# A change to a kernel

A Trainium2 kernel in raw Bass. Each change is traced through the code before it is run; then its result is given, and at the end why.

## The inputs

From the reference program:

~~~python
kernel_name = 'mk_adaln_d1_jaxref_r8_5e3a0b'
~~~

The reference program's inputs, by name, type and shape:

~~~text
L0_attn_x: float32 [4, 1024, 128]
L0_attn_W_q: float32 [128, 128]
L0_attn_W_k: float32 [128, 128]
L0_attn_W_v: float32 [128, 128]
L0_attn_W_o: float32 [128, 128]
L0_ffn_sg: float32 [352, 128]
L0_ffn_su: float32 [352, 128]
L0_ffn_sd: float32 [128, 352]
L0_ffn_rg: float32 [7, 352, 128]
L0_ffn_ru: float32 [7, 352, 128]
L0_ffn_rd: float32 [7, 128, 352]
L0_ffn_wr: float32 [7, 128]
L0_ffn_rb: float32 [7]
L0_c: float32 [4, 128]
L0_wmod: float32 [128, 768]
~~~

## The kernel

This version passes the check below. Parts that the changes do not touch are left out, as marked.

~~~python
from contextlib import ExitStack
import numpy as np
import concourse.bass as bass
from concourse import mybir
F32 = mybir.dt.float32
BF16 = mybir.dt.bfloat16
I32 = mybir.dt.int32
F32R = mybir.dt.float32r
ALU = mybir.AluOpType
ACT = mybir.ActivationFunctionType
AX = mybir.AxisListType
B, S, D = 4, 1024, 128
NH, DK = 16, 8
HQ = 4
NG = NH // HQ
NQ = B * NG
T = 128
TB = S // T
NT = B * TB
CH = 512
NP = 3
RUNS = ((0, NP), (0, 2), (0, 1))
KR = sum(b - a for a, b in RUNS) * DK
HG = 64
KS = HG - NP
HC = HQ // 2
VW = 32
NE, NI = 7, 352
EX = NE + 1
IC = [(0, 128), (128, 128), (256, 96)]
EPS = 1e-5
SCALE = float(DK) ** -0.5
LOW = -3.0e38
CG = CH // T
DW = CH // 2
KW = S + DW
TOP = 2
GRP = 2
GB = B // GRP
GT = NT // GRP
GC = GB * S // CH
NC = GRP * GC
STG = (TOP * GB * S + NE * (T - 1)) // T
ST = GRP * STG
RW = D + 2 * NE
SB = 4
SU = 3 * SB
CST, _at = {}, 0
for _name, _w in (("before", T), ("ones", T), ("steps", GT), ("tiles", STG), ("token", NT), ("pad", RW), ("spare", ST)):
    CST[_name] = (_at, _w)
    _at += _w
CSTW = _at
def key_tile(c, k, at=None):
    q0 = max(0, k - CG * c) * T
    return c, k, q0, q0 if at is None else at
STEPS = [[key_tile(0, 0)], [key_tile(0, 2)], [key_tile(0, 1), key_tile(0, 3, 0)],
         [key_tile(1, 0)], [key_tile(1, 1)], [key_tile(1, 2)], [key_tile(1, 6)], [key_tile(1, 3)], [key_tile(1, 4)],
         [key_tile(1, 5), key_tile(1, 7, 0)]]
NS = len(STEPS)
FROM = [min(at for _, _, _, at in tiles) for tiles in STEPS]
UNTIL = [max(at + CH - q0 for _, _, q0, at in tiles) for tiles in STEPS]
CHUNK_END = [sum(tiles[0][0] <= c for tiles in STEPS) for c in range(S // CH)]
MASKED = [sum(k >= CG * c for tiles in STEPS[:s + 1] for c, k, _, _ in tiles) for s in range(NS)]
assert sorted(t[:2] for tiles in STEPS for t in tiles) == [(c, k) for c in range(S // CH) for k in range(CG * (c + 1))]
assert all(sum(CH - q0 for _, _, q0, _ in tiles) == UNTIL[s] - FROM[s] for s, tiles in enumerate(STEPS))
HEAD_BANKS = [
    [(0, 0, T, True), (2, 0, 3 * T, True)],
    [(1, 0, 2 * T, True), (5, CH, 2 * T, True)],
    [(3, 0, CH, True)],
    [(4, CH, T, True), (6, CH, 3 * T, True)],
    [(7, CH, CH, True)],
] + [[(q, 0, CH, False)] for q in range(CG, TB)]
assert TB == 2 * CG == 8 and sum(w for bank in HEAD_BANKS for _, _, w, _ in bank) == T * TB * (TB + 1) // 2
SLOTS = 3
RING = 3
PAIRED = ((7, 6), (7, 6))
SPARE_BANKS = [[(s, p) for s in range(NS) if STEPS[s][0][0] == 1 - j and FROM[s] >= DW for p in range(2)] for j in range(HC)]
DIFF_AT = {at: (2 - j, j, q) for j in range(2) for at, q in zip(SPARE_BANKS[j], PAIRED[j])}
def halves(rows):
    rows = sorted(rows, reverse=True)
    return [tuple(sorted(rows[k:k + 2])) for k in range(0, len(rows), 2)]
def whole_pieces(j, paired):
    masked = [("masked", 2 * j + g, tuple((q, k0, w) for q, k0, w, _ in bank))
              for bank in HEAD_BANKS if bank[0][3] for g in range(2)]
    return masked + [("plain", 2 * j + g, ((q, 0, CH),)) for q in range(CG, TB) if q not in paired for g in range(2)]
def left_pieces(j, paired):
    return [("left", 2 * j + g, rows) for rows in halves(paired) for g in range(2)]
def early_pieces(j, paired):
    inner, units, out = whole_pieces(j, paired), halves(paired), []
    for t, rows in enumerate(units):
        part = inner[len(inner) * t // len(units):len(inner) * (t + 1) // len(units)]
        out += [("diff", 2 * j + g, rows) for g in range(2)] + part[:2]
        out += [("left", 2 * j + g, rows) for g in range(2)] + part[2:]
    return out
def piece_cost(kind, what):
    return len(what) * (DW + 75) if kind == "left" else sum(w + 70 for _, _, w in what)
def quad_pieces(n):
    near = [(n + 1,) + x for x in left_pieces(0, PAIRED[0]) + whole_pieces(1, PAIRED[1]) + left_pieces(1, PAIRED[1])]
    far = [(n + 2,) + x for x in whole_pieces(0, PAIRED[0])]
    whole = sum(piece_cost(k, w) for _, k, _, w in near + far)
    near, far = near if n + 1 < NQ else [], far if n + 2 < NQ else []
    slots = [((x + 1) / (NS * SLOTS), x) for x in range(NS * SLOTS)]
    plan, at = [], 0
    for k, (group, kind, h, what) in enumerate(near + far):
        slot = next((x for end, x in slots if at < end * whole), NS * SLOTS - 1)
        if kind == "left" and h >= 2:
            slot = max(slot, (SPARE_BANKS[1][0][0] + 1) * SLOTS)
        if near and k == len(near) + min(1, len(far)):
            plan.append((slot, "shift", n + 1, None, None))
        plan.append((slot, kind, group, h, what))
        at += piece_cost(kind, what)
    if near and not far:
        plan.append((7 * SLOTS, "shift", n + 1, None, None))
    units = {NQ - 2: range(4), NQ - 1: range(4, 2 * (B - 1))}.get(n, ())
    if units:
        order = [("turn", units[0])]
        for u in units[1:]:
            order += [("turn", u), ("project", u - 1)]
        order.append(("project", units[-1]))
        first = 3 * SLOTS if n == NQ - 2 else 2
        plan += [(first + k * (NS * SLOTS - first - 2) // len(order), kind, n, None, u)
                 for k, (kind, u) in enumerate(order)]
    out = []
    for x in range(NS * SLOTS):
        if x == 4 * SLOTS and n:
            out.append((x, "norm", n - 1, None, 1))
        if x == 7 * SLOTS:
            out.append((x, "norm", n, None, 0))
        out += [e for e in plan if e[0] == x]
    return out
def first_pieces():
    out = [(None, kind, 0, h, what) for j in range(HC) for kind, h, what in early_pieces(j, range(CG, TB))]
    out.append((None, "shift", 0, None, None))
    early = early_pieces(0, PAIRED[0])
    return out + [(None, kind, 1, h, what) for kind, h, what in early if kind != "left"]
RING_PIECES, RING_AT = [], {}
for _n, _pieces in [("first", first_pieces())] + [(n, quad_pieces(n)) for n in range(NQ)] + [("last", [(None, "norm", NQ - 1, None, 1)])]:
    RING_AT[_n] = range(len(RING_PIECES), len(RING_PIECES) + len(_pieces))
    RING_PIECES += _pieces
RING_INDEX = {e[1:]: x for x, e in enumerate(RING_PIECES)}
BY_ACT = {kind: [x for x, e in enumerate(RING_PIECES) if e[1] == kind] for kind in ("shift", "diff")}
BY_DVE = [x for x, e in enumerate(RING_PIECES) if e[1] not in BY_ACT]
TAKEN = {x: t for which in (BY_DVE, *BY_ACT.values()) for t, x in enumerate(which)}
LEFT_OF = {(e[2], e[3], q): x for x, e in enumerate(RING_PIECES) if e[1] == "left" for q in e[4]}
ABOVE = [[(RING_PIECES[x][2], RING_PIECES[x][3], q) for q in RING_PIECES[x][4]] for x in BY_ACT["diff"]]
ABOVE += [[(n + ahead, 2 * j + g, q) for g in range(2)] for n in range(NQ) for _, (ahead, j, q) in sorted(DIFF_AT.items()) if n + ahead < NQ]
ABOVE_AT = {key: t for t, keys in enumerate(ABOVE) for key in keys}
SHIFT_STEP = {RING_PIECES[x][2]: RING_PIECES[x][0] // SLOTS for x in BY_ACT["shift"] if RING_PIECES[x][0] is not None}
LAST_MAX = {n: max(x for x, e in enumerate(RING_PIECES) if e[2] == n and e[3] is not None) for n in range(NQ)}
FIRST_MAX = {n: min(x for x, e in enumerate(RING_PIECES) if e[2] == n and e[3] is not None) for n in range(NQ)}
def adaln_block(nc, x_d, wq_d, wk_d, wv_d, wo_d, sw_g_d, sw_u_d, sw_d_d, wr_d, rb_d, c_d, wmod_d,
                cos_d, sin_d, eye_d, tri_d, cst_d, ones_d, out_d):
    qs_d = nc.dram_tensor("q_parts_scratch", [NQ, NP, DK * HQ, S], BF16, kind="Internal").ap()
    ks_d = nc.dram_tensor("k_parts_scratch", [NQ, NP, DK * HQ, KW], BF16, kind="Internal").ap()
    slot_d = nc.dram_tensor("slot_rows_scratch", [ST * T, RW], F32, kind="Internal").ap()
    y_d = nc.dram_tensor("routed_results_scratch", [TOP * B * S + ST * T, D], F32, kind="Internal").ap()
    ctx = ExitStack()
    with ctx:
        def sb(name, shape, dt=F32, at=None):
            return (at or ctx).enter_context(nc.sbuf_tensor(name, shape, dt))
        def sem(name):
            return ctx.enter_context(nc.semaphore(name))
        xs = sb("xs", [T, NT, D])
        eye = sb("eye", [128, 128])
        wo = sb("wo", [D, D])
        gate_a = sb("gate_a", [128, B, D])
        wo_gated = sb("wo_gated", [D, B, D])
        gate_b = sb("gate_b", [128, B, D])
        mod2_rows = sb("mod2_rows", [128, 2, B, D])
        cst = sb("cst", [128, CSTW])
        mod1 = sb("mod1", [D, 2, B])
        mod2 = sb("mod2", [D, 2, B])
        y_in = [None, None]
        before_y = ExitStack()
        xn = sb("xn", [T, NT, D], at=before_y)
        before_y.close()
        h2_lo = sb("h2_lo", [D, NT * T], F32R, at=before_y)
        before_y.close()
        y_in[1] = sb("y_second", [T, NT, D])
        o_quads = xn[:].rearrange("p t d -> p (t d)").rearrange("p (k n e) -> p k n e", k=TB, n=NQ)
        o_rows = xn[:].rearrange("p t d -> p (t d)").rearrange("p (k b d) -> p k b d", k=TB, b=B)
        stats = sb("stats", [T, NT, 6])
        mean = sb("mean", [T, NT])
        part_a = sb("part_a", [T, NT])
        part_b = sb("part_b", [T, NT])
        rstd = sb("rstd", [T, NT])
        rb = sb("rb", [128, NE])
        nbias = sb("nbias", [T, NT])
        oT = sb("oT", [D, 2, CH])
        wr = sb("wr", [D, NE])
        hT = sb("hT", [D, 2, CH])
        att = ExitStack()
        v_all = sb("v_all", [T, NQ, TB, HQ * DK], at=att)
        qa, ka = [None] * 3, [None] * 3
        for m in (1, 2, 0):
            qa[m] = sb(f"qa{m}", [128, HC * S], BF16, at=att)
            ka[m] = sb(f"ka{m}", [128, HC * KW], BF16, at=att)
        above = sb("above", [T, HQ, TB - CG, DW], at=att)
        kd = sb("kd", [128, 2, DW], at=att)
        sb("spare", [T, 12 * CH - T - HQ * (TB - CG) * DW - 2 * DW - 3 * HC * DW // 2], at=att)
        v4 = [sb(f"v4_{m}", [T, TB, HQ, VW], at=att) for m in range(3)]
        tri = sb("tri", [T, CH], at=att)
        rowmax = [sb(f"rowmax{m}", [T, HQ, TB], at=att) for m in range(3)]
        leftmax = [sb(f"leftmax{m}", [T, HQ, TB - CG], at=att) for m in range(3)]
        mparts = [sb(f"mparts{m}", [HQ * TB, NP, T], BF16, at=att) for m in range(3)]
        mrest = sb("mrest", [HQ * TB, T], at=att)
        mneg = sb("mneg", [HQ * TB, T], at=att)
        junk = sb("junk", [T, RING, CH], at=att)
        outT = sb("outT", [128, 2, CH], at=att)
        recip = sb("recip", [T, CG, HQ], at=att)
        pre = ExitStack()
        wq = sb("wq", [D, 2, D], at=pre)
        wk = sb("wk", [D, 2, D], at=pre)
        wv = sb("wv", [D, D], at=pre)
        c_t = sb("c_t", [D, B], at=pre)
        c_s = sb("c_s", [D, B], at=pre)
        c_b = sb("c_b", [D, B, 128], at=pre)
        wmod = sb("wmod", [D, 6, D], at=pre)
        cos = sb("cos", [128, S], at=pre)
        sin = sb("sin", [128, S], at=pre)
        rot = sb("rot", [128, 2, 2, 2, CH], at=pre)
        qk_parts = sb("qk_parts", [128, 2, 2, NP, KW], BF16, at=pre)
        pre.close()
        probs = [sb(f"probs{m}", [T, HQ, CH], at=att) for m in range(4)]
        ws_hi = sb("ws_hi", [D, 2, NI], F32R, at=att)
        ws_lo = sb("ws_lo", [D, 2, NI], F32R, at=att)
        w_raw = sb("w_raw", [D, 2, 2, NI], at=att)
        wds = sb("wds", [128, len(IC), D], at=att)
        wds_gated = sb("wds_gated", [128, B, len(IC), D], at=att)
        gtmp = outT
        att.close()
        moe = ctx
        rows = sb("rows", [T, NT, RW], at=moe)
        h2_hi = sb("h2_hi", [D, NT * T], F32R, at=before_y)
        before_y.close()
        y_in[0] = sb("y_first", [T, NT, D], at=moe)
        w_hi = sb("w_hi", [D, NE, 2, NI], F32R, at=moe)
        w_lo = sb("w_lo", [D, NE, 2, NI], F32R, at=moe)
        wd = sb("wd", [128, NE, len(IC), D], at=moe)
        logit = sb("logit", [T, NT, NE], at=moe)
        prob = sb("prob", [T, NT, NE], at=moe)
        rank = sb("rank", [T, GT, NE], at=moe)
        chosen = sb("chosen", [T, GT, NE], at=moe)
        rsum = sb("rsum", [T, GT], at=moe)
        sel = sb("sel", [T, NT, NE], at=moe)
        pick = sb("pick", [T, GT, NE], at=moe)
        tot = sb("tot", [T, GT, NE], at=moe)
        scan = sb("scan", [T, 2, GT, NE], at=moe)
        reached = sb("reached", [T, NE, GT], at=moe)
        tcount = sb("tcount", [T, NE], at=moe)
        tend = sb("tend", [T, 2, NE], at=moe)
        tbase = sb("tbase", [T, NE], at=moe)
        passed = sb("passed", [1, STG, NE], at=moe)
        expert_f = sb("expert_f", [1, STG], at=moe)
        expert = sb("expert", [1, ST], I32, at=moe)
        slot_f = sb("slot_f", [T, TOP, GT], at=moe)
        slot = sb("slot", [T, TOP, NT], I32, at=moe)
        beats = sb("beats", [T, GT, NE, NE], at=moe)
        sg = sb("sg", [128, 2, NI], at=moe)
        srow = sb("srow", [T, SB, RW], at=moe)
        s_weight = sb("s_weight", [T, ST], at=moe)
        s_dest = sb("s_dest", [T, SU], I32, at=moe)
        shared_only = ExitStack()
        sgs = sb("sgs", [128, 3, CH], at=shared_only)
        hid = sb("hid", [128, 2, len(IC), CH], at=shared_only)
        shared_only.close()
        acc = sb("acc", [T, 2, CG, D], at=moe)
        h_hi = sb("h_hi", [D, 2, T], F32R, at=moe)
        h_lo = sb("h_lo", [D, 2, T], F32R, at=moe)
        hid_s = sb("hid_s", [T, 2, NI], at=moe)
        hidT = sb("hidT", [128, 2, len(IC), T], at=moe)
        y_s = sb("y_s", [T, SB, D], at=moe)
        ps = ctx.enter_context(nc.psum_tensor("ps", [128, 8, CH], F32))
        s_c = sem("s_c")
        s_wmod = sem("s_wmod")
        s_eye = sem("s_eye")
        s_wqkv = sem("s_wqkv")
        s_rope = sem("s_rope")
        s_ones = sem("s_ones")
        s_in = sem("s_in")
        s_x = [sem(f"s_x_row{b}") for b in range(B)]
        s_link = sem("s_link")
        s_glink = sem("s_glink")
        s_csilu = sem("s_csilu")
        s_mod1ps = sem("s_mod1ps")
        s_rstd = sem("s_rstd")
        s_vzero = sem("s_vzero")
        s_gsign = sem("s_gsign")
        s_gmag = sem("s_gmag")
        s_gates = sem("s_gates")
        s_cb = sem("s_cb")
        s_modps = sem("s_modps")
        s_mod = sem("s_mod")
        s_wo = sem("s_wo")
        s_raw = sem("s_raw")
        s_var = sem("s_var")
        s_std = sem("s_std")
        s_seen_act, s_seen_pool, s_seen_dve = sem("s_seen_act"), sem("s_seen_pool"), sem("s_seen_dve")
        s_xn = sem("s_xn")
        s_tp = sem("s_tp")
        s_hT = sem("s_hT")
        s_qk = sem("s_qk")
        s_prod = sem("s_prod")
        s_sum = sem("s_sum")
        s_hi = sem("s_hi")
        s_rest = sem("s_rest")
        s_mid = sem("s_mid")
        s_v = sem("s_v")
        s_v_free = sem("s_v_free")
        s_parts = sem("s_parts")
        s_spill = [sem(f"s_spill{m}") for m in range(2)]
        s_qk_in = [sem(f"s_qk_in{m}") for m in range(3)]
        s_ring = sem("s_ring")
        s_ring_free = sem("s_ring_free")
        s_shift_free = sem("s_shift_free")
        s_above = sem("s_above")
        s_kd = sem("s_kd")
        s_kd_hi = sem("s_kd_hi")
        s_kd_rest = sem("s_kd_rest")
        s_kd_mid = sem("s_kd_mid")
        s_kd_low = sem("s_kd_low")
        s_mrest = sem("s_mrest")
        s_mid_part = sem("s_mid_part")
        s_rowmax = sem("s_rowmax")
        s_mparts = sem("s_mparts")
        s_m_in = [sem(f"s_m_in{m}") for m in range(3)]
        s_scores = sem("s_scores")
        s_exp = sem("s_exp")
        s_mask = sem("s_mask")
        s_pv = sem("s_pv")
        s_outT = sem("s_outT")
        s_v4 = sem("s_v4")
        s_ot = sem("s_ot")
        s_oT = sem("s_oT")
        s_proj = sem("s_proj")
# ... lines 336 to 393 left out
        def quad(i, r):
            return 3 * i + r
        def third(i, r):
            return i + r // 3
        def ring_bank(x):
            return 5 + x % RING
        def ring_written(eng, x):
            eng.wait_ge(s_ring, x + 1)
        def ring_taken(eng, x):
            if x >= 0:
                eng.wait_ge({"shift": s_shift_free, "diff": s_above}.get(RING_PIECES[x][1], s_ring_free), TAKEN[x] + 1)
        def quads(eng, body):
            body(0, 0)
            for n in range(1, NQ):
                body((n - 1) // 3, (n - 1) % 3 + 1)
        def slot_steps(eng, first, last, body):
            for s in range(first, last + 1):
                body(0, s)
        def tile(i, r, lag):
            t = SU * i + (r - lag)
            if isinstance(t, int) and not 0 <= t < ST:
                return None
            return t, (r - lag) % SB, SU // SB * i + (r - lag) // SB
        FIRST_PART = (slice(0, TB), slice(TB, NT))
        TURN = (5, 6)
        GROUPED = 7
        PART = (slice(0, (B - 1) * TB), slice((B - 1) * TB, NT))
        GTILES = [slice(g * GT, (g + 1) * GT) for g in range(GRP)]
        def turned(n):
            return hT[:, n % 2, :] if n % 4 < 2 else oT[:, n % 2, :]
        def needs(eng, semaphore, value):
            if not (isinstance(value, int) and value <= 0):
                eng.wait_ge(semaphore, value)
        @block.sync
        def _(sp):
# ... lines 429 to 439 left out
            def spill(b):
                for p, cut in enumerate((s_hi, s_mid, s_parts)):
                    for w, scr in enumerate((qs_d, ks_d)):
                        sp.wait_ge(cut, (b * 2 + 1) * 2 + w + 1)
                        if w:
                            sp.wait_ge((s_kd_hi, s_kd_mid, s_kd_low)[p], b + 1)
                        at = NP - 1 - p if w else p
                        dst = scr[b * NG:(b + 1) * NG, at, :, :].rearrange("g r s -> r g s")
                        sp.dma_start(dst, qk_parts[:, b % 2, w, p, 0:KW if w else S]).then_inc(s_spill[b % 2], 16)
# ... lines 449 to 462 left out
            def load_shift(i, r):
                m = r % 3
                sp.wait_ge(s_mparts, quad(i, r) + 1)
                for g in range(2):
                    for p in range(NP):
                        row = g * HG + KS + p
                        sp.dma_start(qa[m][row:row + 1, :].rearrange("o (a t) -> o a t", t=T),
                                     mparts[m][g * HC * TB:(g + 1) * HC * TB, p, :]).then_inc(s_m_in[m], 16)
            UNIT = 16 * 2 * NP
# ... lines 472 to 497 left out
            def load_expert(e):
                if e == 0:
                    sp.wait_ge(s_ws_lo, 1)
                elif e >= 2:
                    sp.wait_ge(s_wlo, e - 1)
                sp.dma_start(w_raw[:, e % 2, 0, :], sw_g_d[1 + e, :, :]).then_inc(s_wraw[e % 2], 16)
                sp.dma_start(w_raw[:, e % 2, 1, :], sw_u_d[1 + e, :, :]).then_inc(s_wraw[e % 2], 16)
# ... lines 505 to 512 left out
            def load_rows(i, r):
                at = tile(i, r, -SB - 1)
                if at:
                    t, j, times = at
                    needs(sp, s_rowT, t - SB + 1)
                    needs(sp, s_meta, t - SB + 1)
                    sp.dma_start(srow[:, j, :], slot_d[bass.ds(t * T, T), :]).then_inc(s_srow[j], 16)
# ... lines 520 to 532 left out
            def read_results(g):
                for j in range(SB):
                    sp.wait_ge(s_y_out[j], 16 * ((STG * (g + 1) + SB - 1 - j) // SB))
                for n in range(g * GC, (g + 1) * GC):
                    for k in range(TOP):
                        sp.dma_start(y_in[k][:, n * CG:(n + 1) * CG, :], yv[k, :, n * CG:(n + 1) * CG, :]).then_inc(s_y_in[n], 16)
            def store(g):
                for n in range(g * GC, (g + 1) * GC):
                    sp.wait_ge(s_res, n + 1)
                    sp.dma_start(ov[:, n * CG:(n + 1) * CG, :], xs[:, n * CG:(n + 1) * CG, :]).then_inc(s_out, 16)
# ... lines 543 to 557 left out
            def values(i, r):
                m = r % 3
                nc.gpsimd.tensor_copy(v4[m][:, :, :, 0:DK],
                                      v_all[:, bass.ds(quad(i, r), 1), :, :].rearrange("p n k (h d) -> p (n k) h d", h=HQ)
                                      ).then_inc(s_v4, 1)
# ... lines 563 to 601 left out
            def shared_weights(n):
                if n == 0:
                    pool.wait_ge(s_ws_hi, 1)
                    nc.gpsimd.tensor_tensor(ws_lo[:], w_raw[:, 0, :, :], ws_hi[:].bitcast(F32), ALU.subtract).then_inc(s_ws_lo, 1)
                else:
                    c, (i0, w) = n - 1, IC[n - 1]
                    pool.wait_ge(s_wds, 16 * len(IC))
                    nc.gpsimd.tensor_tensor(wds_gated[0:w, :, c, :], wds[0:w, c:c + 1, :].to_broadcast((w, B, D)),
                                            gate_b[0:w, :, :], ALU.mult).then_inc(s_wds_gated, 1)
            def shift_parts(n):
                part = [mparts[n % 3][:, p, :] for p in range(NP)]
                pool.wait_ge(s_shift_free, n + 1)
                nc.gpsimd.tensor_tensor(mrest[:], mneg[:], part[0], ALU.subtract).then_inc(s_mrest, 1)
                pool.wait_ge(s_mrest, n + 1)
                nc.gpsimd.tensor_copy(part[1], mrest[:]).then_inc(s_mid_part, 1)
                pool.wait_ge(s_mid_part, n + 1)
                nc.gpsimd.tensor_tensor(part[2], mrest[:], part[1], ALU.subtract).then_inc(s_mparts, 1)
                pool.wait_ge(s_mparts, n + 1)
# ... lines 620 to 641 left out
            def scatter(k, t):
                nc.gpsimd.indirect_dma_start(slot_d, bass.IndirectOffsetOnAxis(ap=slot[:, k, t:t + 1], axis=0),
                                             rows[:, t, :], None).then_inc(s_scatter[t // GT], 16)
            def modulate_rows(n):
                b, ts = n * CG // TB, slice(n * CG, (n + 1) * CG)
                pool.wait_ge(s_tp2, n + 1)
                pool.sem_inc(s_seen_pool, 1)
                nc.gpsimd.tensor_tensor(rows[:, ts, 0:D], rows[:, ts, 0:D],
                                        mod2_rows[:, 1, b:b + 1, :].to_broadcast((T, CG, D)), ALU.mult).then_inc(s_scaled, 1)
                pool.wait_ge(s_scaled, n + 1)
                pool.sem_inc(s_seen_pool, 1)
                nc.gpsimd.tensor_tensor(rows[:, ts, 0:D], rows[:, ts, 0:D],
                                        mod2_rows[:, 0, b:b + 1, :].to_broadcast((T, CG, D)), ALU.add).then_inc(s_rows, 1)
# ... lines 655 to 663 left out
            def scatter_second(n):
                k, t = n // GT, GT + n % GT
                if n % GT == 0:
                    pool.wait_ge(s_slot, TOP + k + 1)
                scatter(k, t)
# ... lines 669 to 721 left out
            def normalise1(n):
                act.wait_ge(s_rstd, 1)
                for t in range(n * CG, (n + 1) * CG):
                    last = nc.scalar.activation(xn[:, t, :], xs[:, t, :], ACT.Identity, scale=rstd[:, t:t + 1],
                                                bias=nbias[:, t:t + 1])
                last.then_inc(s_xn, 1)
            def modulate(n):
                b, u = n // 2, n % 2
                act.wait_ge(s_tp, n + 1)
                act.sem_inc(s_seen_act, 1)
                nc.scalar.activation(hT[:, u, :], ps[:, u, :], ACT.Identity, scale=mod1[:, 0, b:b + 1],
                                     bias=mod1[:, 1, b:b + 1]).then_inc(s_hT, 1)
# ... lines 734 to 764 left out
            def shift_out(n):
                x = RING_INDEX["shift", n, None, None]
                neg = ps[0:HQ * TB, ring_bank(x), 0:T]
                ring_written(act, x)
                if n:
                    act.wait_ge(s_mparts, n)
                nc.scalar.activation(mneg[:], neg, ACT.Copy, scale=-1.0)
                nc.scalar.activation(mparts[n % 3][:, 0, :], neg, ACT.Copy, scale=-1.0).then_inc(s_shift_free, 1)
            def room_above(keys):
                if keys[0][0]:
                    ring_taken(act, max(LEFT_OF[n - 1, h, q] for n, h, q in keys))
            def keep_above(x):
                _, _, n, h, rows = RING_PIECES[x]
                room_above(ABOVE[TAKEN[x]])
                ring_written(act, x)
                nc.scalar.activation(above[:, h, rows[0] - CG:rows[-1] - CG + 1, :],
                                     ps[:, ring_bank(x), 0:len(rows) * DW].rearrange("p (q w) -> p q w", w=DW), ACT.Relu).then_inc(s_above, 1)
            def keep_beside(n, s, p):
                ahead, j, q = DIFF_AT[s, p]
                if n + ahead < NQ:
                    room_above(ABOVE[ABOVE_AT[n + ahead, 2 * j, q]])
                    nc.scalar.activation(above[:, 2 * j:2 * j + 2, q - CG, :], ps[:, 2 * p:2 * p + 2, 0:DW], ACT.Relu).then_inc(s_above, 1)
            def copy_out(i, r, c):
                n = quad(i, r)
                act.wait_ge(s_pv, n * NS + CHUNK_END[c])
                if n:
                    ring_written(act, RING_INDEX["norm", n - 1, None, c])
                nc.scalar.activation(outT[:, c, :], ps[:, 4, :], ACT.Copy).then_inc(s_outT, 1)
# ... lines 793 to 819 left out
            def deviation(g):
                ts = PART[g]
                act.wait_ge(s_var2, g + 1)
                nc.scalar.activation(rstd[:, ts], rstd[:, ts], ACT.Sqrt).then_inc(s_std2, 1)
            def normalise(n):
                act.wait_ge(s_rstd2, 1 if n * CG < PART[0].stop else 2)
                for t in range(n * CG, (n + 1) * CG):
                    last = nc.scalar.activation(rows[:, t, 0:D], xs[:, t, :], ACT.Identity, scale=rstd[:, t:t + 1],
                                                bias=nbias[:, t:t + 1])
                last.then_inc(s_xn2, 1)
            def modulate2(n):
                b, u = n * CG // TB, n % 2
                act.wait_ge(s_tp2, n + 1)
                needs(act, s_lg, n - 3)
                needs(act, s_split2, n - 3)
                act.sem_inc(s_seen_act, 1)
                nc.scalar.activation(turned(n), ps[:, TURN[u], :], ACT.Identity, scale=mod2[:, 0, b:b + 1],
                                     bias=mod2[:, 1, b:b + 1]).then_inc(s_hT2, 1)
                nc.scalar.activation(h2_hi[:, n * CH:(n + 1) * CH], ps[:, TURN[u], :], ACT.Identity,
                                     scale=mod2[:, 0, b:b + 1], bias=mod2[:, 1, b:b + 1]).then_inc(s_h2_hi, 1)
            def first_part(e):
                act.wait_ge(s_wraw[e % 2], 32 * (e // 2 + 1))
                nc.scalar.activation(w_hi[:, e, :, :], w_raw[:, e % 2, :, :], ACT.Copy).then_inc(s_whi, 1)
            def exp7(g):
                act.wait_ge(s_max7, g + 1)
                nc.scalar.activation(prob[:, GTILES[g], :], logit[:, GTILES[g], :], ACT.Exp).then_inc(s_exp7, 1)
            def silu(n):
                for c, (i0, w) in enumerate(IC):
                    g = n * len(IC) + c
                    act.wait_ge(s_gu, g + 1)
                    needs(act, s_hid, g - len(IC) + 1)
                    nc.scalar.activation(sgs[0:w, c, :], ps[0:w, 2 * (g % 2), :], ACT.Silu).then_inc(s_silu, 1)
# ... lines 852 to 925 left out
        def _(dve):
            chain = [0]
            def link(ins):
                chain[0] += 1
                ins.then_inc(s_link, 1)
                dve.wait_ge(s_link, chain[0])
            V = nc.vector
            dve.sem_inc(s_prod, 2)
            dve.sem_inc(s_hT, 2)
            def tile_stats(t0, count):
                for j in range(count):
                    V.bn_stats(stats[:, bass.ds(t0 + j, 1), :].rearrange("p o s -> p (o s)"),
                               xs[:, bass.ds(t0 + j, 1), :].rearrange("p o s -> p (o s)"))
            def variance(ts, done):
                m0, q0, m1, q1 = stats[:, ts, 1], stats[:, ts, 2], stats[:, ts, 4], stats[:, ts, 5]
                link(V.drain())
                V.tensor_tensor(part_a[:, ts], m0, m1, ALU.subtract)
                V.tensor_tensor(part_b[:, ts], q0, q1, ALU.add)
                link(V.tensor_tensor(mean[:, ts], m0, m1, ALU.add))
                V.tensor_tensor(part_a[:, ts], part_a[:, ts], part_a[:, ts], ALU.mult)
                V.tensor_scalar(part_b[:, ts], part_b[:, ts], 1.0 / D, EPS, ALU.mult, ALU.add)
                link(V.tensor_scalar(mean[:, ts], mean[:, ts], 0.5, None, ALU.mult))
                V.scalar_tensor_tensor(rstd[:, ts], part_a[:, ts], 0.25, part_b[:, ts], ALU.mult, ALU.add).then_inc(done, 1)
            def scale1(g):
                ts = FIRST_PART[g]
                dve.wait_ge(s_std, g + 1)
                link(V.reciprocal(rstd[:, ts], rstd[:, ts]))
            def scale2(g):
                ts = PART[g]
                dve.wait_ge(s_std2, g + 1)
                link(V.reciprocal(rstd[:, ts], rstd[:, ts]))
                V.scalar_tensor_tensor(nbias[:, ts], mean[:, ts], -1.0, rstd[:, ts], ALU.mult, ALU.mult).then_inc(s_rstd2, 1)
# ... lines 958 to 986 left out
                def products(w):
                    dve.wait_ge(s_qk, n * 2 + w + 1)
                    if n >= 2:
                        dve.wait_ge(s_parts, (n - 2) * 2 + w + 1)
                    V.tensor_tensor(ra[w], ps[:, 2 + 2 * w, :], cos[:, cols], ALU.mult)
                    V.tensor_tensor(rb_[w], ps[:, 3 + 2 * w, :], sin[:, cols], ALU.mult).then_inc(s_prod, 1)
                def rotated(w):
                    dve.wait_ge(s_prod, n * 2 + w + 3)
                    V.tensor_tensor(ra[w], ra[w], rb_[w], ALU.add).then_inc(s_sum, 1)
                def rest(w):
                    dve.wait_ge(s_hi, n * 2 + w + 1)
                    V.tensor_tensor(rb_[w], ra[w], qk_parts[:, b % 2, w, 0, cols], ALU.subtract).then_inc(s_rest, 1)
# ... lines 999 to 1004 left out
            def masked_maxima(m, bank, h, parts):
                at = 0
                for q, k0, w in parts:
                    last = V.tensor_tensor_reduce(out=junk[:, bank - 5, at:at + w], in0=ps[:, bank, at:at + w],
                                                  in1=tri[:, CH - w:CH], scale=1.0, scalar=LOW, op0=ALU.add, op1=ALU.max,
                                                  accum_out=rowmax[m][:, h, q:q + 1])
                    at += w
                return last
            def full_max(m):
                V.tensor_tensor(rowmax[m][:, :, CG:TB], rowmax[m][:, :, CG:TB], leftmax[m][:], ALU.max).then_inc(s_rowmax, 1)
            dve.wait_ge(s_in, 16 * 5)
            def ring_item(x):
                _, kind, n, h, what = RING_PIECES[x]
                m, bank = n % 3, ring_bank(x)
                if kind in BY_ACT:
                    return
                ring_written(dve, x)
                if h is not None:
                    row = h % 2 * HC + h // 2
                    dve.sem_inc(s_seen_dve, 1)
                    if kind == "masked":
                        last = masked_maxima(m, bank, row, what)
                    elif kind == "left":
                        dve.wait_ge(s_above, max(ABOVE_AT[n, h, q] for q in what) + 1)
                        for k, q in enumerate(what):
                            cols = slice(k * DW, (k + 1) * DW)
                            last = V.tensor_tensor_reduce(out=junk[:, bank - 5, cols], in0=ps[:, bank, cols],
                                                          in1=above[:, h, q - CG, :], scale=1.0, scalar=LOW, op0=ALU.add,
                                                          op1=ALU.max, accum_out=leftmax[m][:, row, q - CG:q - CG + 1])
                    else:
                        q = what[0][0]
                        last = V.reduce_max(leftmax[m][:, row, q - CG:q - CG + 1], ps[:, bank, :], AX.X)
                    last.then_inc(s_ring_free, 1)
                    if x == LAST_MAX[n]:
                        ring_taken(dve, x)
                        full_max(m)
                elif kind == "turn":
                    V.tensor_copy(oT[:, what % 2, :], ps[:, bank, :]).then_inc(s_ring_free, 1)
                elif kind == "project":
                    xt = xs[:, what * CG:(what + 1) * CG, :]
                    V.tensor_tensor(xt, xt, ps[:, bank, :].rearrange("p (j d) -> p j d", j=CG), ALU.add).then_inc(s_ring_free, 1)
                    ring_taken(dve, x)
                    tile_stats(what * CG, CG)
                elif kind == "norm":
                    if RING_PIECES[x - 1][1] == "norm":
                        ring_taken(dve, x - 1)
                    c = what
                    src = ps[:, bank, :].rearrange("p (j h w) -> p j h w", j=CG, h=HQ)
                    V.reciprocal(recip[:], src[:, :, :, DK]).then_inc(s_link, 1)
# ... lines 1054 to 1065 left out
            def chunk(n):
                return slice(n * CG, (n + 1) * CG)
# ... lines 1068 to 1076 left out
            def second2(n):
                cols = slice(n * CH, (n + 1) * CH)
                dve.wait_ge(s_h2_hi, n + 1)
                dve.sem_inc(s_seen_dve, 1)
                V.tensor_tensor(h2_lo[:, cols], turned(n), h2_hi[:, cols].bitcast(F32), ALU.subtract).then_inc(s_split2, 1)
            def logits(n):
                dve.wait_ge(s_lg, n + 1)
                V.tensor_tensor(logit[:, chunk(n), :], ps[:, TURN[n % 2], 0:CG * NE].rearrange("p (j e) -> p j e", j=CG),
                                rb[:].unsqueeze(1).to_broadcast((T, CG, NE)), ALU.add).then_inc(s_lg_free, 1)
            def table(name, p=128):
                at, w = CST[name]
                return cst[0:p, at:at + w]
            def over(x, n):
                return x.unsqueeze(2).to_broadcast((T, GT, n))
            def softmax_shift(g):
                x = logit[:, GTILES[g], :]
                dve.wait_ge(s_lg_free, (g + 1) * GC)
                link(V.tensor_reduce(rsum[:], x, AX.X, ALU.max))
                V.tensor_tensor(x, x, over(rsum[:], NE), ALU.subtract).then_inc(s_max7, 1)
            def softmax_scale(g):
                x = prob[:, GTILES[g], :]
                dve.wait_ge(s_exp7, g + 1)
                link(V.reduce_sum(rsum[:], x, AX.X))
                link(V.reciprocal(rsum[:], rsum[:]))
                link(V.tensor_tensor(x, x, over(rsum[:], NE), ALU.mult))
# ... lines 1102 to 1117 left out
            def weights(g):
                x = prob[:, GTILES[g], :]
                link(V.tensor_tensor(x, x, sel[:, GTILES[g], :], ALU.mult))
                link(V.reduce_sum(rsum[:], x, AX.X))
                link(V.reciprocal(rsum[:], rsum[:]))
                V.tensor_tensor(rows[:, GTILES[g], D:D + NE], x, over(rsum[:], NE), ALU.mult)
                V.scalar_tensor_tensor(rows[:, GTILES[g], D + NE:RW], rank[:], float(B * S),
                                       over(table("token")[:, GTILES[g]], NE), ALU.mult, ALU.add)
            def prefix(g):
                dve.wait_ge(s_prefix, g + 1)
                total = ps[:, GROUPED, GT * NE:2 * GT * NE].rearrange("p (t e) -> p t e", t=GT)
                V.tensor_copy(tot[:], total)
                link(V.tensor_copy(scan[:, 0, :, :], total))
                cur, step = 0, 1
                while step < GT:
                    V.tensor_copy(scan[:, 1 - cur, 0:step, :], scan[:, cur, 0:step, :])
                    link(V.tensor_tensor(scan[:, 1 - cur, step:GT, :], scan[:, cur, step:GT, :],
                                         scan[:, cur, 0:GT - step, :], ALU.add))
                    cur, step = 1 - cur, 2 * step
                return scan[:, cur, :, :]
# ... lines 1138 to 1152 left out
            def slots(g, incl):
                before = ps[:, GROUPED, 0:GT * NE].rearrange("p (t e) -> p t e", t=GT)
                link(V.tensor_tensor(tot[:], incl, tot[:], ALU.subtract))
                link(V.tensor_tensor(tot[:], tot[:], before, ALU.add))
                link(V.tensor_tensor(tot[:], tot[:], tbase[:].unsqueeze(1).to_broadcast((T, GT, NE)), ALU.add))
                link(V.tensor_tensor(rows[:, GTILES[g], D + NE:RW].bitcast(I32), rows[:, GTILES[g], D + NE:RW], tot[:], ALU.subtract))
                for k in range(TOP):
                    link(V.tensor_scalar(pick[:], rank[:], float(k), None, ALU.is_equal))
                    link(V.tensor_tensor(chosen[:], pick[:], tot[:], ALU.mult))
                    link(V.reduce_sum(slot_f[:, k, :], chosen[:], AX.X))
                    V.tensor_copy(slot[:, k, GTILES[g]], slot_f[:, k, :]).then_inc(s_slot, 1)
            def experts(g, end):
                link(V.tensor_tensor(passed[:], table("tiles", 1).unsqueeze(2).to_broadcast((1, STG, NE)),
                                     end[0:1, :].unsqueeze(1).to_broadcast((1, STG, NE)), ALU.is_ge))
                link(V.reduce_sum(expert_f[:], passed[:], AX.X))
                V.tensor_scalar(expert[:, g * STG:(g + 1) * STG], expert_f[:], float(NE - 1), None, ALU.min).then_inc(s_expert, 1)
            def modulate_rows(n):
                b, ts = n * CG // TB, chunk(n)
                dve.wait_ge(s_tp2, n + 1)
                dve.sem_inc(s_seen_dve, 1)
                link(V.tensor_tensor(rows[:, ts, 0:D], rows[:, ts, 0:D],
                                     mod2_rows[:, 1, b:b + 1, :].to_broadcast((T, CG, D)), ALU.mult))
                V.tensor_tensor(rows[:, ts, 0:D], rows[:, ts, 0:D],
                                mod2_rows[:, 0, b:b + 1, :].to_broadcast((T, CG, D)), ALU.add).then_inc(s_rows_second, 1)
            def hidden(n, c):
                g, (i0, w) = n * len(IC) + c, IC[c]
                dve.wait_ge(s_silu, g + 1)
                if n >= 2:
                    dve.wait_ge(s_dn, n - 1)
                V.tensor_tensor(hid[0:w, n % 2, c, :], sgs[0:w, c, :], ps[0:w, 2 * (g % 2) + 1, :], ALU.mult).then_inc(s_hid, 1)
            def shared_sum(n):
                dve.wait_ge(s_dn, n + 1)
                V.tensor_tensor(xs[:, chunk(n), :], xs[:, chunk(n), :], ps[:, 4, :].rearrange("p (j d) -> p j d", j=CG),
                                ALU.add).then_inc(s_shared, 1)
            def second_part(e):
                dve.wait_ge(s_whi, e + 1)
                V.tensor_tensor(w_lo[:, e, :, :], w_raw[:, e % 2, :, :], w_hi[:, e, :, :].bitcast(F32),
                                ALU.subtract).then_inc(s_wlo, 1)
# ... lines 1191 to 1266 left out
            def combine(n, part):
                ts = chunk(n)
                if part == 0:
                    dve.wait_ge(s_y_in[n], 16 * TOP)
                    link(V.tensor_tensor(acc[:, n % 2, :, :], y_in[0][:, ts, :], y_in[1][:, ts, :], ALU.add))
                elif part == 1:
                    link(V.tensor_tensor(acc[:, n % 2, :, :], acc[:, n % 2, :, :],
                                         gate_b[:, n * CG // TB:n * CG // TB + 1, :].to_broadcast((T, CG, D)), ALU.mult))
                else:
                    V.tensor_tensor(xs[:, ts, :], xs[:, ts, :], acc[:, n % 2, :, :], ALU.add).then_inc(s_res, 1)
# ... lines 1277 to 1301 left out
        def _(pe):
            MM = nc.tensor.matmul
# ... lines 1304 to 1309 left out
            def turn(n):
                u = n % 2
                pe.wait_ge(s_xn, n + 1)
                pe.wait_ge(s_hT, n + 1)
                for j in range(CG):
                    last = nc.tensor.transpose(ps[:, u, j * T:(j + 1) * T], xn[:, n * CG + j, :], eye[:])
                last.then_inc(s_tp, 1)
# ... lines 1317 to 1342 left out
            def row_scores(m, bank, h, parts):
                g0, c0, d0 = h % 2 * HG, h // 2 * S, h // 2 * KW
                at = 0
                for q, k0, w in parts:
                    last = MM(ps[:, bank, at:at + w], qa[m][g0:g0 + KS, c0 + q * T:c0 + (q + 1) * T],
                              ka[m][g0:g0 + KS, d0 + k0:d0 + k0 + w], start=True, stop=True)
                    at += w
                return last
            def ring_write(x):
                _, kind, n, h, what = RING_PIECES[x]
                m, bank = n % 3, ring_bank(x)
                ring_taken(pe, x - RING)
                if h is not None:
                    if x == FIRST_MAX[n]:
                        pe.wait_ge(s_qk_in[m], (n // 3 + 1) * (2 * 2 * len(RUNS) * 16))
                    parts = what
                    if kind in ("diff", "left"):
                        parts = tuple((q, S if kind == "diff" else DW, DW) for q in what)
                    last = row_scores(m, bank, h, parts)
                elif kind == "turn":
                    b, u = what // 2, what % 2
                    for j in range(CG):
                        last = nc.tensor.transpose(ps[:, bank, j * T:(j + 1) * T], o_rows[:, u * CG + j, b, :], eye[:])
                elif kind == "project":
                    b, u = what // 2, what % 2
                    pe.wait_ge(s_wo, 1)
                    ring_taken(pe, RING_INDEX["turn", n, None, what])
                    for j in range(CG):
                        last = MM(ps[:, bank, j * D:(j + 1) * D], oT[:, u, j * T:(j + 1) * T], wo_gated[:, b, :],
                                  start=True, stop=True)
                elif kind == "shift":
                    pe.wait_ge(s_rowmax, n + 1)
                    last = nc.tensor.transpose(ps[0:HQ * TB, bank, 0:T],
                                               rowmax[m][:].rearrange("p h q -> p (h q)"), eye[:])
                else:
                    pe.wait_ge(s_outT, 2 * n + what + 1)
                    for j in range(CG):
                        last = nc.tensor.transpose(ps[:, bank, j * T:(j + 1) * T], outT[:, what, j * T:(j + 1) * T], eye[:])
                last.then_inc(s_ring, 1)
            pe.wait_ge(s_v_free, 2 * B)
# ... lines 1383 to 1406 left out
                def ring_entries(slot):
                    while todo and RING_PIECES[todo[0]][0] <= slot:
                        h = RING_PIECES[todo[0]][3]
                        ring_write(todo.pop(0))
                        group[0] = h % 2 if h is not None else None
# ... lines 1412 to 1448 left out
            def turn_normalised(n):
                u = n % 2
                pe.wait_ge(s_xn2, n + 1)
                if n < 2:
                    pe.wait_ge(s_ring_free, len(BY_DVE))
                else:
                    pe.wait_ge(s_h2_hi, n - 1)
                    pe.wait_ge(s_lg_free, n - 1)
                for j in range(CG):
                    last = nc.tensor.transpose(ps[:, TURN[u], j * T:(j + 1) * T], rows[:, n * CG + j, 0:D], eye[:])
                last.then_inc(s_tp2, 1)
            def router(n):
                pe.wait_ge(s_h2_hi, n + 1)
                for j in range(CG):
                    last = MM(ps[:, TURN[n % 2], j * NE:(j + 1) * NE], turned(n)[:, j * T:(j + 1) * T], wr[:], start=True, stop=True)
                last.then_inc(s_lg, 1)
            def counts(g):
                pe.wait_ge(s_sel, g + 1)
                needs(pe, s_slot, TOP * g)
                for name, at in (("before", 0), ("ones", 1)):
                    c0, w = CST[name]
                    last = MM(ps[:, GROUPED, at * GT * NE:(at + 1) * GT * NE], cst[:, c0:c0 + w],
                              sel[:, GTILES[g], :].rearrange("p t e -> p (t e)"), start=True, stop=True)
                last.then_inc(s_prefix, 1)
            def gate_up(n, pieces=range(len(IC))):
                cols = slice(n * CH, (n + 1) * CH)
                for c in pieces:
                    i0, w = IC[c]
                    at = n * len(IC) + c
                    needs(pe, s_hid, at - 1)
                    pe.wait_ge(s_split2, n + 1)
                    for g in range(2):
                        trio = ((ws_hi, h2_hi[:, cols]), (ws_lo, h2_hi[:, cols]), (ws_hi, h2_lo[:, cols]))
                        for k, (wt, ht) in enumerate(trio):
                            last = MM(ps[0:w, 2 * (at % 2) + g, :], wt[:, g, i0:i0 + w], ht, start=(k == 0), stop=(k == 2))
                    last.then_inc(s_gu, 1)
            def down(n):
                pe.wait_ge(s_hid, (n + 1) * len(IC))
                needs(pe, s_shared, n)
                for j in range(CG):
                    for c, (i0, w) in enumerate(IC):
                        last = MM(ps[:, 4, j * D:(j + 1) * D], hid[0:w, n % 2, c, j * T:(j + 1) * T],
                                  wds_gated[0:w, n * CG // TB, c, :], start=(c == 0), stop=(c == len(IC) - 1))
                last.then_inc(s_dn, 1)
# ... lines 1493 to 1540 left out
            def expert_of(i, t, r):
                if r in known and r >= 0 and known[r][0] is i:
                    return known[r][1]
                known[r] = i, load_expert(t)
                return known[r][1]
            def load_expert(t):
                return pe.value_load(expert[0:1, bass.ds(t, 1)], min_val=0, max_val=NE - 1)
# ... lines 1548 to 1587 left out
_INS = ["x", "wq", "wk", "wv", "wo", "gate", "up", "down", "wr", "rb", "c", "wmod", "cos", "sin", "eye", "tri", "cst", "ones"]
def kernel(L0_attn_x, L0_attn_W_q, L0_attn_W_k, L0_attn_W_v, L0_attn_W_o, L0_ffn_sg, L0_ffn_su, L0_ffn_sd,
# ... lines 1590 to 1592 left out
    def rows(w, swap):
        w = np.asarray(w).reshape(NG, HQ, DK, D)
        if swap:
            w = w[:, :, [d ^ 1 for d in range(DK)], :]
        return w.transpose(2, 1, 0, 3).reshape(D, D).T
    def both(w):
        return np.stack([rows(w, False), rows(w, True)])
# ... lines 1600 to 1606 left out
    cst = {"before": np.arange(T)[:, None] < np.arange(T)[None, :], "ones": np.ones((T, T)),
           "steps": np.tile(T * np.arange(GT), (T, 1)), "tiles": np.tile(np.arange(STG), (T, 1)),
# ... lines 1609 to 1612 left out
    def experts(shared, routed):
        return np.concatenate([np.asarray(shared)[None], np.asarray(routed)])
# ... lines 1615 to 1625 left out
    for name, a in zip(_INS, vals):
        a = np.ascontiguousarray(a)
        arrays[f"in_{name}"] = a
        args.append(nc.dram_tensor(f"in_{name}", a.shape, mybir.dt.from_np(a.dtype), kind="ExternalInput").ap())
    out = nc.dram_tensor("out", (B * S, D), F32, kind="ExternalOutput").ap()
# ... lines 1631 to 1634 left out
~~~

## The check

Each version is built for the chip and then run in the instruction-level simulator with its race detector on. The run must end, and the outputs must be finite and agree with the reference within bounds. A version can fail by a data race, a semaphore race, a deadlock, NaN or inf, wrong values, a read of memory that it has not written, or a refusal by the build. The simulator fills memory that was never written with NaN and refuses most reads of bytes that still belong to an earlier tile. The race detector takes semaphore waits and drains, with what follows from them, as order. Queue order serves between TensorE's matmuls and transposes, except in the row-tile case below; on another engine it does not order a compute instruction's write after an earlier compute instruction's read, whatever the distance. It also counts as data races, when nothing orders them, two engines on one PSUM bank and 32-partition quadrant, reads included; two matmuls from different row tiles of one tiling mode into one bank and quadrant; and two Pool instructions in which different Q7 cores both read or both write the same 16 partitions, the cores being counted from each operand's start partition. A wait on an engine's compute instruction covers its earlier compute instructions. Most reads of SBUF or PSUM bytes last written under another tensor's name are refused, padding included.

## Change 1, to the kernel above

~~~diff
--- before.py
+++ after.py
@@ -73,7 +73,7 @@
 assert TB == 2 * CG == 8 and sum(w for bank in HEAD_BANKS for _, _, w, _ in bank) == T * TB * (TB + 1) // 2
 SLOTS = 3
 RING = 3
-PAIRED = ((7, 6), (7, 6))
+PAIRED = ((), ())
 SPARE_BANKS = [[(s, p) for s in range(NS) if STEPS[s][0][0] == 1 - j and FROM[s] >= DW for p in range(2)] for j in range(HC)]
 DIFF_AT = {at: (2 - j, j, q) for j in range(2) for at, q in zip(SPARE_BANKS[j], PAIRED[j])}
 def halves(rows):
@@ -131,8 +131,7 @@
 def first_pieces():
     out = [(None, kind, 0, h, what) for j in range(HC) for kind, h, what in early_pieces(j, range(CG, TB))]
     out.append((None, "shift", 0, None, None))
-    early = early_pieces(0, PAIRED[0])
-    return out + [(None, kind, 1, h, what) for kind, h, what in early if kind != "left"]
+    return out + [(None, kind, 1, h, what) for kind, h, what in whole_pieces(0, PAIRED[0])]
 RING_PIECES, RING_AT = [], {}
 for _n, _pieces in [("first", first_pieces())] + [(n, quad_pieces(n)) for n in range(NQ)] + [("last", [(None, "norm", NQ - 1, None, 1)])]:
     RING_AT[_n] = range(len(RING_PIECES), len(RING_PIECES) + len(_pieces))
~~~

### Trace

1. The hunks in order.
   - `PAIRED = ((), ())` alters `DIFF_AT`, `ABOVE`, `whole_pieces`, `left_pieces`, and the slots in `quad_pieces`. It touches ring banks 5 to 7, `above`, `leftmax`, and the counts of `s_above`, `s_ring_free` and `s_ring`.
   - `first_pieces` now takes quad 1's heads 0 and 1 from `whole_pieces(0, PAIRED[0])`, in place of filtered `early_pieces`.

2. Does quad 0 lose anything? It still uses `early_pieces(j, range(CG, TB))`. `halves` gives (6,7) and (4,5), so each j gets two diff/left units and all ten masked pieces. These diffs are now the only entries of `BY_ACT["diff"]`.

3. Is every later row maximum formed? `whole_pieces(j, ())` has 5 masked banks x 2 heads = 10 pieces, plus rows 4, 5, 6, 7 plain x 2 = 8, making 18.
   - Quad 1 gets j=0 from `first_pieces` and j=1 from quad 0's `near`. Quad 2 gets j=0 from quad 0's `far` and j=1 from quad 1's `near`. Quad 15 gets j=0 from quad 13 and j=1 from quad 14.
   - The plain branch writes `leftmax[m][:, row, q - CG:q - CG + 1]` from 512 PSUM columns, and the masked branch writes rowmax for the right half of the same row. `full_max` reads both.
   - So leftmax for rows 6 and 7 is written before it is read, with the same left-half maximum that diff plus left gave.

4. Why was the second hunk needed? With `paired` empty, `early_pieces` has no units and its loop emits nothing, so quad 1 would lose heads 0 and 1. `whole_pieces` supplies all 18.

5. Do the `s_above` counts still match? `ABOVE` now holds only quad 0's diffs, and the comprehension over `DIFF_AT` adds none. `keep_above` increments once per diff, and "left" waits `ABOVE_AT + 1`, now asked only for quad 0. `room_above` skips because `keys[0][0]` is 0, so `LEFT_OF` is not consulted for a missing quad. The DVE read of `above` follows the ACT write through that wait.

6. Can `keep_beside` fail? `DIFF_AT[s, p]` would raise a KeyError if called at (1,0), (1,1), (6,0) or (6,1). Its caller, and the PE code that writes those diffs, lie in omitted lines. The printed table is the natural gate, but the gate itself is not visible; nothing printed shows an unguarded call.

7. Slots for a middle quad. The masked cost per head is 652+652+582+652+582 = 3120, plain is 4 x 582 = 2328, so one j costs 10896 and `whole` is 21792, or 726.4 per slot.
   - Near pieces end before 10896, by slot 14. The first far piece is at exactly 15 slots, hence slot 15.
   - The shift stands at k=19, at=11548, or 15.9: slot 15. Formerly it was 11868/659.47 = 17.996: slot 17. `SHIFT_STEP` is 5 both times.

8. Can the shift wait in a circle? PE waits `s_rowmax, n + 1`, which `full_max` gives at `LAST_MAX[n]`, the last near piece, k=17. It lies before the shift, with one far piece between. DVE needs no later ring item to reach it. That circle is absent.

9. What about entries after the shift? k=19 is x+1, k=20 (12200, slot 16) is x+2, and k=21 (12852, slot 17) is x+3. The last waits for `s_shift_free` within step 5; formerly this wait fell in slot 19, step 6. ACT's `shift_out` needs `s_ring` of the shift and `s_mparts` of the previous quad. Neither depends on slot 17. Where ACT stands relative to its exponentials is in omitted lines; a residual deadlock risk remains, without a printed cycle.

10. The tail. For quad 14, `far` is empty, so the shift for 15 is at slot 21, as before, after near pieces at slots up to 14. Turns start at slot 9: 9, 11, 13, 16, 18, 20, 23, 25 for eight entries. Each project follows its turn and waits `ring_taken` on it; the order turn, turn, project keeps the two `oT` halves safe. Quad 15 has neither near nor far, as before.

11. PSUM safety. The Trainium skill's PSUM page makes any two engines on one bank and quadrant at the same time a collision. A new plain write follows `ring_taken(pe, x - RING)`, which selects the right semaphore by kind and the recomputed `TAKEN`. The DVE read follows `ring_written`. Different row tiles, at partitions 0 and 64, meet a bank only after that wait.

12. Buffer reuse across three quads. Far work for n+2 overwrites the maxima of n-1. PE transposed rowmax of n-1 at an earlier ring entry, so the `s_ring` wait of the new piece covers that read. For `qa`/`ka`, `FIRST_MAX` is recomputed and PE waits `s_qk_in` there; the reload's own waits are omitted.

13. Operands: `reduce_max` reads one PSUM input and writes SBUF fp32, which is legal. No allocation grows.

14. Weighing: coverage, counts and ring order agree. The riskiest access is the new plain read of rows 6 and 7, closed by `ring_written(dve, x)` and `ring_taken(pe, x - RING)`. Doubt remains over the omitted `DIFF_AT` guard and ACT's shift order. The forecast is that the version should pass.

Verdict before the run: it passes the check (chance of passing: 80 in 100).

### Result

The version passed the check. It also gave the right result on a Trainium2 chip.

## Why change 1 passed

A near version read memory that it had not written, or went out of bounds:

~~~text
RuntimeError: Attempt to read data for sbuf tensor rowmax1 (id: 44) accessed memory that's partially uninitialized
~~~

From that version to this one:

~~~diff
--- before.py
+++ after.py
@@ -132,6 +132,5 @@
     out = [(None, kind, 0, h, what) for j in range(HC) for kind, h, what in early_pieces(j, range(CG, TB))]
     out.append((None, "shift", 0, None, None))
-    early = early_pieces(0, PAIRED[0])
-    return out + [(None, kind, 1, h, what) for kind, h, what in early if kind != "left"]
+    return out + [(None, kind, 1, h, what) for kind, h, what in whole_pieces(0, PAIRED[0])]
 RING_PIECES, RING_AT = [], {}
 for _n, _pieces in [("first", first_pieces())] + [(n, quad_pieces(n)) for n in range(NQ)] + [("last", [(None, "norm", NQ - 1, None, 1)])]:
~~~

The change breaks most easily in quad 1's heads 0 and 1. With `PAIRED = ((), ())`, `halves` returns no units. The loop `for t, rows in enumerate(units)` in `early_pieces` then never runs, so the masked and plain pieces held in `inner` vanish along with the diff and left pieces. No other line supplies heads 0 and 1 of quad 1: quad 0's `near` gives `whole_pieces(1, PAIRED[1])`, and its `far` belongs to quad 2.

The line `for kind, h, what in whole_pieces(0, PAIRED[0])` closes this with 10 masked and 8 plain pieces. Those write the rowmax and leftmax entries of rows 0 and 2 of the head axis before `full_max` and the shift's transpose read them.

The near version differs only there and keeps `early = early_pieces(0, PAIRED[0])`, which is empty. Its message names `rowmax1`, "partially uninitialized". Quad 1 uses m = 1, and half of its heads were written, which fits. The reader is likely `full_max(1)`; the message does not name the instruction. The deciding rule, that most reads of unwritten memory are refused, comes from the check and the message.

The other half also holds. From quad 1 on, rows 6 and 7 now get their left maximum from the plain branch, and `ABOVE` shrinks to quad 0's diffs together with its waits.

The trace in hindsight. Step 4 decided the case: it saw that `early_pieces` emits nothing with no units and that quad 1 would lose heads 0 and 1. The near version's message confirms it. Step 3 supplies the matching coverage count of 18 pieces for later quads.

Recounted and right: 3120 per masked head, 10896 per j, 726.4 per slot, the shift at slot 15 against 17 before, and the eight tail slots from 9 to 25.

Steps 6, 9 and 12 left points on omitted lines: the `DIFF_AT` guard, where ACT stands relative to its exponentials, and the `qa`/`ka` reload waits. The pass settles the first two as no build error and no deadlock; the simulator reported no race for the third.

To carry over. When a table that drives a piece generator is emptied, run each generator with the empty input and check that work merely interleaved with the removed items is still emitted for every group and head, the prologue's first groups included.
